# A change to a kernel

A Trainium2 kernel in raw Bass. Each change is traced through the code before it is run; then its result is given, and at the end why.

## The inputs

From the reference program:

~~~python
kernel_name = 'mk_seq_preln_d1_jaxref_r8_c82277'
_drawn_inputs = setup_inputs
def setup_inputs(seed: int=0):
    np.random.seed(seed)
    _w = jnp.asarray
    def _L0_attn_setup():
        import jax, jax.numpy as jnp
        import numpy as np
        D_ATT_IN = 128
        NUM_HEADS = 16
        D_Q = 64
        D_V = 64
        D_MODEL = 128
        def _trunc_normal(key, shape, std):
            return jax.random.truncated_normal(key, -3.0, 3.0, shape, dtype=jnp.float32) * std
        key = jax.random.key(seed)
        k_x, k_q, k_k, k_v, k_o = jax.random.split(key, 5)
        def init_w(k, out_f, in_f):
            s = np.sqrt(2.0 / (in_f + out_f))
            return _trunc_normal(k, (out_f, in_f), s)
        return {'in_features': jax.random.normal(k_x, (4, 256, D_ATT_IN), dtype=jnp.float32), 'w_q': init_w(k_q, NUM_HEADS * D_Q, D_ATT_IN), 'w_k': init_w(k_k, NUM_HEADS * D_Q, D_ATT_IN), 'w_v': init_w(k_v, NUM_HEADS * D_V, D_ATT_IN), 'w_o': init_w(k_o, D_MODEL, NUM_HEADS * D_V)}
    _L0_attn_in = _L0_attn_setup()
    def _L0_ffn_setup():
        import jax, jax.numpy as jnp
        import numpy as np
        E, K, D, H = (8, 2, 128, 256)
        B, S = (1, 128)
        def _grouped_swiglu(x_sorted, counts, w1, w2, w3):
            if hasattr(jax.lax, 'ragged_dot'):
                gs = counts.astype(jnp.int32)
                h = jax.nn.silu(jax.lax.ragged_dot(x_sorted, w1, gs)) * jax.lax.ragged_dot(x_sorted, w3, gs)
                return jax.lax.ragged_dot(h, w2, gs)
            pos = jnp.arange(x_sorted.shape[0])
            eid = jnp.searchsorted(jnp.cumsum(counts), pos, side='right')
            out = jnp.zeros((x_sorted.shape[0], w2.shape[-1]), x_sorted.dtype)
            for e in range(w1.shape[0]):
                xm = jnp.where((eid == e)[:, None], x_sorted, 0.0)
                he = jax.nn.silu(xm @ w1[e]) * (xm @ w3[e])
                out = out + he @ w2[e]
            return out
        key = jax.random.key(seed)
        k0, k1, k2, k3, k4 = jax.random.split(key, 5)
        sD = 1.0 / np.sqrt(D)
        sH = 1.0 / np.sqrt(H)
        return {'hidden_states': jax.random.normal(k0, (B, S, D), jnp.float32), 'gate_w': jax.random.normal(k1, (E, D), jnp.float32) * sD, 'w1': jax.random.normal(k2, (E, D, H), jnp.float32) * sD, 'w2': jax.random.normal(k3, (E, H, D), jnp.float32) * sH, 'w3': jax.random.normal(k4, (E, D, H), jnp.float32) * sD}
    _L0_ffn_in = _L0_ffn_setup()
    _d = {'L0_attn_in_features': _L0_attn_in['in_features'], 'L0_attn_w_q': _L0_attn_in['w_q'], 'L0_attn_w_k': _L0_attn_in['w_k'], 'L0_attn_w_v': _L0_attn_in['w_v'], 'L0_attn_w_o': _L0_attn_in['w_o'], 'L0_ffn_gate_w': _L0_ffn_in['gate_w'], 'L0_ffn_w1': _L0_ffn_in['w1'], 'L0_ffn_w2': _L0_ffn_in['w2'], 'L0_ffn_w3': _L0_ffn_in['w3']}
    _x0 = _d['L0_attn_in_features']
    _d['L0_attn_in_features'] = jax.random.normal(jax.random.fold_in(jax.random.key(seed), 1), (4, 1024, 128), dtype=_x0.dtype)
    del _x0
    return _d
def setup_inputs(seed=0):
    import zlib
    import numpy as np
    out = dict(_drawn_inputs(seed))
    spreads = {}
    factors = {}
    for name, (base, spread) in spreads.items():
        noise = np.random.default_rng([zlib.crc32(name.encode()), seed]).standard_normal(out[name].shape)
        drawn = base * np.exp(spread * noise) if base else spread * noise
        out[name] = jnp.asarray(drawn.astype(out[name].dtype))
    for name, factor in factors.items():
        out[name] = (out[name] * factor).astype(out[name].dtype)
    return out
~~~

## The kernel

This version passes the check below. Parts that the changes do not touch are left out, as marked.

~~~python
from contextlib import ExitStack
import numpy as np
import concourse.bass as bass
from concourse import mybir
P = 128
B, S, D = 4, 1024, 128
E, H, K = 8, 256, 2
F_ATT = 1024
EPS = 1e-5
N_TOK = B * S
QT = S // P
PAIR = 2
NU = PAIR * QT
N_TILES = B * QT
FC = F_ATT // P
GROUPS = [(a, 4) for a in range(0, N_TILES, 4)]
MOST = max(n for _, n in GROUPS)
NG = len(GROUPS)
HEAD, NEXT = 2, 4
# ... lines 20 to 25 stand in the diff
OUT_LANES = 2 * LANES
MOST_TILES = (K * N_TOK + E * (P - 1)) // P
NT = -(-MOST_TILES // LANES) * LANES
SPARE = NT - K * N_TOK // P
HALF = 4
ROWS_HALF = K * P * sum(n for _, n in GROUPS[:HALF + 1])
# ... lines 32 to 36 left out
assert (ROWS_HALF + E * (P - 1)) // P - NT0 <= NEAR
# ... lines 38 to 42 left out
IN_RANGE = "counts add up to K * N_TOK, and the expert number of a list entry is clamped to E - 1"
WIDE = H // P * D
# ... lines 45 to 54 left out
WRITE_AT = [67, 70]
def pieces(c):
    a, apart = CHUNKS[c]
# ... lines 58 to 67 stand in the diff
    ALU, ACT, AX = mybir.AluOpType, mybir.ActivationFunctionType, mybir.AxisListType
    ds = bass.ds
    xs = nc.dram_tensor("expert_rows", (XS_ROWS, ROW), f32, kind="Internal").ap()
    yb = nc.dram_tensor("choice_rows", (YB_ROWS, D), f32, kind="Internal").ap()
    ctx = ExitStack()
    with ctx:
        def sb(name, shape, dt=f32):
            return ctx.enter_context(nc.sbuf_tensor(name, shape, dt))
        def pb(name):
            return ctx.enter_context(nc.psum_tensor(name, [P, 512], f32))
        def sem(name):
            return ctx.enter_context(nc.semaphore(name))
        X = sb("X", [P, N_TILES, D])
        W = sb("W", [P, E * SET])
# ... lines 82 to 89 stand in the diff
        onesb = sb("onesb", [P, P], bf16)
        halves = sb("halves", [P, STAT1_GROUP])
        iota8 = sb("iota8", [P, E])
# ... lines 93 to 107 stand in the diff
        ve1, ve2 = sb("ve1", [P, N_TILES]), sb("ve2", [P, N_TILES])
# ... lines 109 to 115 stand in the diff
        newc, seen = sb("newc", [P, NG, E], bf16), sb("seen", [P, NG + 1, E], bf16)
        place = sb("place", [P, N_TILES, E])
        picked = sb("picked", [P, 2, MOST, K, E])
# ... lines 119 to 134 left out
        ysb, ydest = sb("ysb", [P, OUT_LANES, D]), sb("ydest", [P, OUT_LANES], u32)
        yf = XX[:, 0:ZF * K * FIN, :].rearrange("p (z k i) d -> p z k i d", z=ZF, k=K)
        pS = [ctx.enter_context(nc.psum_tensor(f"scores{i}", [P, 1024], f32)) for i in range(2)]
        pT, (pM, pO) = [pb("turned0"), pb("turned1")], [pb("mixed"), pb("weighed")]
        bank = [pS[0][:, 0:512], pS[0][:, 512:], pS[1][:, 0:512], pS[1][:, 512:], *pT, pM, pO]
        x_head, x_next, x_mid, x_tail = sem("x_head"), sem("x_next"), sem("x_mid"), sem("x_tail")
        wqk_lo_in, wqk_hi_in, wv_in, wo_in, gw_in, w_in = sem("wqk_lo_in"), sem("wqk_hi_in"), sem("wv_in"), sem("wo_in"), sem("gw_in"), sem("w_in")
# ... lines 142 to 147 stand in the diff
        xn_rdy, xx_mm, xx_ev, tl_mm, tl_ev = sem("xn_rdy"), sem("xx_mm"), sem("xx_ev"), sem("tl_mm"), sem("tl_ev")
        s_mm, max_rdy, p_rdy = sem("s_mm"), sem("max_rdy"), sem("p_rdy")
        pt_mm, pt_ev, pv_mm, rinv_rdy, x1_rdy = sem("pt_mm"), sem("pt_ev"), sem("pv_mm"), sem("rinv_rdy"), sem("x1_rdy")
        x2_rdy, top_rdy, topi_rdy = sem("x2_rdy"), sem("top_rdy"), sem("topi_rdy")
        dlog_rdy, elog_rdy, hot_rdy, chosen_rdy = sem("dlog_rdy"), sem("elog_rdy"), sem("hot_rdy"), sem("chosen_rdy")
        newc_rdy, seen_rdy, rank_mm, place_rdy, picked_rdy = sem("newc_rdy"), sem("seen_rdy"), sem("rank_mm"), sem("place_rdy"), sem("picked_rdy")
        esum_rdy, einv_rdy, row_rdy = sem("esum_rdy"), sem("einv_rdy"), sem("row_rdy")
        scattered = [sem(f"scattered{gr}") for gr in range(NG)]
        held = sem("held")
        listing, list_rdy, pad0_rdy, padded = sem("listing"), sem("list_rdy"), sem("pad0_rdy"), sem("padded")
        xt_in = [sem(f"xt_in{j}") for j in range(LANES)]
        y_out = [sem(f"y_out{q}") for q in range(OUT_LANES)]
        xT_mm, xT_rdy, h_mm, sil_rdy, g_rdy = sem("xT_mm"), sem("xT_rdy"), sem("h_mm"), sem("sil_rdy"), sem("g_rdy")
        Wt_rdy, y_mm, y_rdy = sem("Wt_rdy"), sem("y_mm"), sem("y_rdy")
        yf_in = [sem(f"yf_in{j}") for j in range(ZF)]
        sum0, sum1, out_done = sem("sum0"), sem("sum1"), sem("out_done")
# ... lines 164 to 166 left out
        def is_tile(u):
            return 0 <= u < N_TILES
        def blocks(u):
            return u % NU // PAIR + 1
        def keys_of(u):
            return u // NU * NU + u % PAIR, u
        def chunks(u):
            return sum(-(-blocks(v) // 4) for v in range(u))
        def token_tile(u):
            return u // NU * NU + (u % PAIR) * QT + u % NU // PAIR
        def group_at(s, lag):
            return next((gr for gr, (a, n) in enumerate(GROUPS) if a + n - 1 + lag == s), None)
        def wait(eng, semaphore, count):
# ... lines 180 to 188 stand in the diff
            return sum(has_tl(z) for z in range(-TV_LEAD, s + 1))
        def xx_apart(s):
            return s < N_TILES and (s < 0 or blocks(s) * P <= 512)
        def xx_bank(s):
            return pS[s % 2][:, 512:] if xx_apart(s) else pM[:, :]
        LAST_SLOT = N_TILES - 1 + LANES
        assert PLACE_LAG <= LANES
        FIRST_STORE = N_TILES + 3
        def product_bank(m, j):
            return pO if isinstance(m, int) and m == 0 else bank[6 + j % 2]
        block = ctx.enter_context(nc.Block())
        @block.sync
        def _(sp):
            xv = x.rearrange("b (i p) d -> p b i d", p=P)
            Xv = X[:, :, :].rearrange("p (b i) d -> p b i d", b=B)
            sp.dma_start(wo_sb, w_o).then_inc(wo_in, 16)
# ... lines 205 to 211 stand in the diff
                sp.dma_start(wk_sb[:, c:c + FC // 2, :], wkv[:, c:c + FC // 2, :]).then_inc(arrived, 16)
            for b in range(PAIR):
                sp.dma_start(Xv[:, b, HEAD:NEXT, :], xv[:, b, HEAD:NEXT, :]).then_inc(x_next, 16)
            for b in range(PAIR):
                sp.dma_start(Xv[:, b, NEXT:QT, :], xv[:, b, NEXT:QT, :]).then_inc(x_mid, 16)
            for b in range(PAIR, B):
                sp.dma_start(Xv[:, b, :, :], xv[:, b, :, :]).then_inc(x_tail, 16)
            for half, w in enumerate((w1, w3)):
                sp.dma_start(We[:, :, half * H:(half + 1) * H], w.rearrange("e p h -> p e h")).then_inc(w_in, 16)
            sp.dma_start(w2_sb[:, :].rearrange("p (e d) -> p e d", d=D),
                         w2.rearrange("e (t p) d -> p (e t) d", p=P)).then_inc(w_in, 16)
            sp.wait_ge(pads_rdy, N_PADS)
            sp.dma_start(xs[E * STRETCH:XS_ROWS, :].rearrange("(j p) c -> p j c", p=P),
                         padrows[:, E:, :]).then_inc(padded, 16)
            def load(m, pads=(), between=False):
                _, firsts = nc.values_load_multi_w_load_instructions(
                    row0[0:1, ds(m * LANES, LANES)], engines=[sp.engine], min_val=0, max_val=XS_ROWS - P,
                    skip_runtime_bounds_check_because=IN_RANGE)
                for j, r in enumerate(firsts):
                    if not isinstance(m, int) or m >= 1:
                        sp.wait_ge(y_rdy, m * LANES + j - LANES + 1)
                    sp.dma_start(xt[:, j, :], xs[ds(r, P), :]).then_inc(xt_in[j], 16)
                    for e in range(j, len(pads), LANES):
                        sp.dma_start(xs[ds(pads[e], P), :], padrows[:, e, :]).then_inc(padded, 16)
                    if between:
                        after_load(m * LANES + j)
            def rows_of(groups):
                for gr in groups:
                    sp.wait_ge(scattered[gr], 16 * K * GROUPS[gr][1])
            rows_of(range(HALF + 1))
            sp.wait_ge(list_rdy, 1)
            load(0)
            with sp.Fori(1, M0 - 1) as m:
                load(m)
            sp.wait_ge(pad0_rdy, 1)
            _, starts = nc.values_load_multi_w_load_instructions(
                pad0[0:1, :], engines=[sp.engine], min_val=0, max_val=XS_ROWS - P,
# ... lines 249 to 251 left out
            sp.wait_ge(padded, 16 * (E + 1))
            sp.wait_ge(list_rdy, 2)
            yv = yb[0:K * N_TOK, :].rearrange("(k c p i) d -> p k c i d", k=K, c=NF, i=FIN)
            def fetch(c):
                wait(sp, sum1, c - ZF + 1)
                for k in range(K):
                    sp.dma_start(yf[:, c % ZF, k, :, :], yv[:, k, c, :, :]).then_inc(yf_in[c % ZF], 16)
            def write(c):
                sp.wait_ge(sum1, c + 1)
                for n, z in pieces(c):
                    sp.dma_start(ov[:, n:n + z, :], X[:, n:n + z, :]).then_inc(out_done, 16)
            def after_load(t):
                if t == FETCH_AT[0]:
                    for q in range(OUT_LANES):
                        sp.wait_ge(y_out[q], 16 * len(range(q, NT0 + NEAR, OUT_LANES)))
# ... lines 267 to 276 left out
            for q in range(OUT_LANES):
                sp.wait_ge(y_out[q], 16 * len(range(q, NT, OUT_LANES)))
            for c in range(N_EARLY, NF):
                fetch(c)
            sp.wait_ge(out_done, 16 * sum(len(pieces(c)) for c in range(NF)))
        @block.gpsimd
        def _(pool):
            nc.gpsimd.memset(identf[:, :], 0.0).then_inc(const0, 1)
# ... lines 285 to 288 left out
            def rstd_1(u0):
                t = slice(u0, u0 + STAT1_GROUP)
                pool.wait_ge(ve1_rdy, u0 // STAT1_GROUP + 1)
                nc.gpsimd.tensor_tensor(rstd1[:, t], ve1[:, t], halves[:, :], ALU.pow).then_inc(rstd1_rdy, 1)
            def rstd_2(u):
                pool.wait_ge(ve2_rdy, u + 1)
                nc.gpsimd.tensor_tensor(rstd2[:, u:u + 1], ve2[:, u:u + 1], halves[:, 0:1],
                                        ALU.pow).then_inc(rstd2_rdy, 1)
# ... lines 297 to 301 left out
            def mask_constants():
# ... lines 303 to 308 left out
                nc.gpsimd.tensor_copy(identb[:, :], identf[:, :]).then_inc(consts, 1)
# ... lines 310 to 312 left out
            def routing_constants():
# ... lines 314 to 332 left out
                nc.gpsimd.memset(rows[:, :, :, D:ROW], 0.0).then_inc(pads_rdy, 1)
            def scatter(gr, u, k):
                if (u, k) == (GROUPS[gr][0], 0):
                    pool.wait_ge(row_rdy, gr + 1)
                nc.gpsimd.indirect_dma_start(
                    xs, bass.IndirectOffsetOnAxis(ap=slots[:, u, k:k + 1], axis=0),
                    rows[:, u % ROWS_RING, k, :], None).then_inc(scattered[gr], 16)
# ... lines 340 to 353 left out
            for s in range(LAST_SLOT + 1):
                u = s + STAT1_EARLY
                if is_tile(u) and u % STAT1_GROUP == STAT1_GROUP - 1:
                    rstd_1(u - STAT1_GROUP + 1)
                if waiting and is_tile(s):
                    pool.wait_ge(xx_ev, n_xx(s))
                    scatter(*waiting.pop(0))
                if is_tile(s - X1_LAG):
                    rstd_2(s - X1_LAG)
                gr = group_at(s, PLACE_LAG)
                if gr is not None:
                    a, n = GROUPS[gr]
                    waiting += [(gr, v, k) for v in range(a, a + n) for k in range(K)]
                if waiting and is_tile(s):
                    pool.wait_ge(pt_ev, chunks(s + 1))
                    scatter(*waiting.pop(0))
                if waiting and is_tile(s + 1) and blocks(s) > 4:
# ... lines 371 to 391 left out
        def _(pe):
            mm = nc.tensor.matmul
            def mixed_read(s):
                if has_tl(s - 1):
                    pe.wait_ge(tl_ev, n_tl(s - 1))
                else:
                    wait(pe, xx_ev, n_xx(s - 1))
                gr = group_at(s - 1, RANK_LAG)
                if gr is not None:
                    pe.wait_ge(place_rdy, gr + 1)
            def transposes(s):
                if xx_apart(s):
                    wait(pe, xx_ev, n_xx(s - 2))
# ... lines 405 to 418 stand in the diff
                for c in range(0, w, 512):
                    n = min(512, w - c) // P
                    first = k0 + PAIR * (c // P)
                    keys = XX[:, first:first + PAIR * (n - 1) + 1:PAIR, :]
                    mm(pS[u % 2][:, c:c + n * P], TL[:, u, 0:P], keys, start=True, stop=c + 512 < w)
                mm(pS[u % 2][:, w - P:w], identb[:, :], maskb[:, :], start=False, stop=True).then_inc(s_mm, 1)
            def projections(s):
                if xx_apart(s):
                    pe.wait_ge(xx_ev, n_xx(s))
                    mixed_read(s)
                else:
# ... lines 430 to 442 stand in the diff
                    n = chunks(u) + c
                    wait(pe, pt_ev, n - 1)
                    for kt in range(4 * c, min(4 * c + 4, blocks(u))):
                        i = nc.tensor.transpose(pT[n % 2][:, kt % 4 * P:(kt % 4 + 1) * P],
                                                Pr[:, u % 2, kt * P:(kt + 1) * P], identf[:, :])
                    i.then_inc(pt_mm, 1)
            def ranks(gr):
                a, n = GROUPS[gr]
                pe.wait_ge(chosen_rdy, gr + 1)
                wait(pe, seen_rdy, gr)
                pe.wait_ge(tl_ev, n_tl(a + n - 1 + RANK_LAG))
                R_ = pM[:, 0:n * E].rearrange("p (a e) -> p a e", a=n)
                if gr in (HALF, NG - 1):
                    pe.wait_ge(seen_rdy, gr + 1)
                    mm(pM[:, n * E:(n + 1) * E], onesb[:, :], seen[:, gr + 1, :], start=True, stop=True)
                mm(R_, onesb[:, :], seen[:, gr:gr + 1, :].to_broadcast([P, n, E]), start=True, stop=False)
                for b in range(n - 1):
                    mm(R_[:, b + 1:, :], onesb[:, :], chosen[:, a + b:a + b + 1, :].to_broadcast([P, n - 1 - b, E]),
                       start=False, stop=False)
# ... lines 462 to 491 stand in the diff
                if c == FC // 2:
                    pe.wait_ge(wqk_hi_in, 32)
                i = mm(pS[0][:, 0:P], wq_sb[:, c, :], wk_sb[:, c, :], start=c == 0, stop=c == FC - 1)
            i.then_inc(A_mm, 1)
# ... lines 496 to 502 stand in the diff
                nc.tensor.transpose(bank[j % 2][:, 0:P], xt[:, j, 0:D], identf[:, :]).then_inc(xT_mm, 1)
            def up(m, j):
# ... lines 505 to 507 left out
                for c in range(2 * H // P):
                    i = mm(bank[2 + j % RING][:, c * P:(c + 1) * P], Wt[:, j % RING, c * P:(c + 1) * P],
                           xT[:, j % 2, :], start=True, stop=True)
                i.then_inc(h_mm, 1)
            def down(m, j, w):
                t = m * LANES + j
                pe.wait_ge(g_rdy, t + 1)
                if not isinstance(m, int) or m > 0:
                    pe.wait_ge(y_rdy, t - 1)
# ... lines 517 to 523 stand in the diff
                           start=c == 0, stop=c == H // P - 1)
                i.then_inc(y_mm, 1)
            def weights_of(m):
# ... lines 527 to 530 left out
            def step(m, j, w):
# ... lines 532 to 534 left out
                if m_is_0 and has_xx(N_TILES + j):
# ... lines 536 to 539 left out
                    down(m + (j - 2) // LANES, (j - 2) % LANES, w[LIST0 + j - 2])
                if m_is_0 and has_tl(N_TILES + j):
                    projections(N_TILES + j)
                if m_is_0 and group_at(N_TILES + j, RANK_LAG) is not None:
                    ranks(group_at(N_TILES + j, RANK_LAG))
            for s in range(1 - XT_LEAD, N_TILES):
                if s > 1 - XT_LEAD:
                    transposes(s)
                if is_tile(s + S_LEAD):
                    scores(s + S_LEAD)
                if has_tl(s):
                    projections(s)
                if is_tile(s):
                    turn(s)
                if group_at(s, RANK_LAG) is not None:
                    ranks(group_at(s, RANK_LAG))
                if is_tile(s - PV_LAG):
                    weigh(s - PV_LAG)
# ... lines 558 to 580 left out
                step(M_TILES - 1, j, w)
            for j in range(LANES - 2, LANES):
                down(M_TILES - 1, j, w[LIST0 + j])
# ... lines 584 to 600 stand in the diff
                    w = (min(4 * c + 4, blocks(u)) - 4 * c) * P
                    act.wait_ge(pt_mm, n + 1)
                    copy(PT[:, u % 2, 4 * c * P:4 * c * P + w], pT[n % 2][:, 0:w], ACT.Copy).then_inc(pt_ev, 1)
            def exps(u):
                w = blocks(u) * P
                act.wait_ge(max_rdy, u + 1)
                copy(Pr[:, u % 2, 0:w], pS[u % 2][:, 0:w], ACT.Exp, bias=negmax[:, u:u + 1], scale=1.0,
# ... lines 608 to 613 left out
            def stage(m, j, w):
                copy(Wt[:, j % RING, :], W[:, ds(w * (SET // WIDE), SET)], ACT.Copy).then_inc(Wt_rdy, 1)
            def silu(m, j):
                act.wait_ge(h_mm, m * LANES + j + 1)
                copy(sil[:, j % RING, :], bank[2 + j % RING][:, 0:H], ACT.Silu).then_inc(sil_rdy, 1)
            def exp_logits(gr):
                a, n = GROUPS[gr]
                act.wait_ge(dlog_rdy, gr + 1)
                copy(elog[:, a:a + n, :], dlog[:, a:a + n, :], ACT.Exp).then_inc(elog_rdy, 1)
            for s in range(-XT_LEAD, LAST_SLOT + 1):
# ... lines 624 to 629 left out
                    for j in range(AHEAD):
                        stage(0, j, w[j])
                if s >= N_TILES:
# ... lines 633 to 642 stand in the diff
                    act.wait_ge(A_mm, 1)
                    copy(A_sb[:, :], pS[0][:, 0:P], ACT.Copy, scale=float(F_ATT) ** -0.5).then_inc(A_rdy, 1)
                if s >= N_TILES:
                    stage(*divmod(s - N_TILES + AHEAD, LANES), w[s - N_TILES + AHEAD])
                if has_tl(s):
                    out_tl(s)
                if is_tile(s):
# ... lines 650 to 657 stand in the diff
                    silu(m, j)
                    stage(m + (j + AHEAD) // LANES, (j + AHEAD) % LANES, w[j])
            act.wait_ge(list_rdy, 2)
# ... lines 661 to 670 left out
            for c in range(N_EARLY, NF):
                act.wait_ge(sum1, c + 1)
                for n, z in pieces(c):
                    act.dma_start(ov[:, n:n + z, :], X[:, n:n + z, :]).then_inc(out_done, 16)
        @block.vector
        def _(dve):
            v = nc.vector
            def stats1(u):
                v.bn_stats(bn1[:, u, :], X[:, token_tile(u), :]).then_inc(bn1_rdy, 1)
# ... lines 680 to 682 left out
            def variance1(u0):
                t = slice(u0, u0 + STAT1_GROUP)
                dve.wait_ge(mv1_rdy, u0 + STAT1_GROUP)
                v.tensor_scalar(ve1[:, t], mv1[:, t, 1], EPS, None, ALU.add).then_inc(ve1_rdy, 1)
            def norm1(u):
                dve.wait_ge(rstd1_rdy, u // STAT1_GROUP + 1)
# ... lines 689 to 694 stand in the diff
                                negate=True).then_inc(max_rdy, 1)
            def inverse(u):
                dve.wait_ge(p_rdy, u + 1)
                v.reciprocal(rinv[:, u:u + 1], rowsum[:, u:u + 1]).then_inc(rinv_rdy, 1)
            def attend(u):
                dve.wait_ge(rinv_rdy, u + 1)
# ... lines 701 to 706 stand in the diff
            def aggregate2(u):
                dve.wait_ge(bn2_rdy, u + 1)
                v.bn_aggr(mv2[:, u, :], bn2[:, u, :]).then_inc(mv2_rdy, 1)
            def variance2(u):
                dve.wait_ge(mv2_rdy, u + 1)
                v.tensor_scalar(ve2[:, u:u + 1], mv2[:, u, 1:2], EPS, None, ALU.add).then_inc(ve2_rdy, 1)
            def norm2(u):
                dve.wait_ge(rstd2_rdy, u + 1)
                gr = GROUPS_OF.get(u - ROWS_RING)
                if gr is not None and u - ROWS_RING == GROUPS[gr][0]:
                    dve.wait_ge(scattered[gr], 16 * K * GROUPS[gr][1])
                v.tensor_scalar(rows[:, u % ROWS_RING, :, 0:D],
# ... lines 719 to 729 stand in the diff
                dve.wait_ge(topi_rdy, a + n)
# ... lines 731 to 738 stand in the diff
                with nc.allow_low_precision("counts of at most 4"):
                    v.tensor_reduce(newc[:, gr, :], chosen[:, t, :].rearrange("p a e -> p e a"), AX.X,
# ... lines 741 to 746 stand in the diff
                if gr in (HALF, NG - 1):
                    link(v.tensor_copy(cnt[:, gr // (NG - 1), :], pM[0:1, n * E:(n + 1) * E]))
                v.tensor_tensor(place[:, a:a + n, :], pM[:, 0:n * E].rearrange("p (a e) -> p a e", a=n),
                                stretch0[:, :].unsqueeze(1).to_broadcast([P, n, E]), ALU.add).then_inc(place_rdy, 1)
            def place_rows(gr):
                a, n = GROUPS[gr]
                t = slice(a, a + n)
                r = slice(a % ROWS_RING, a % ROWS_RING + n)
                dve.wait_ge(place_rdy, gr + 1)
                v.tensor_tensor(picked[:, gr % 2, 0:n, :, :], hot[:, t, :, :],
                                place[:, t, :].unsqueeze(2).to_broadcast([P, n, K, E]),
                                ALU.mult).then_inc(picked_rdy, 1)
                dve.wait_ge(elog_rdy, gr + 1)
                v.tensor_reduce(esum[:, t], elog[:, t, :], AX.X, ALU.add).then_inc(esum_rdy, 1)
                for h in range(PAIR):
                    i0 = a % NU // PAIR
                    v.tensor_copy(rows[:, r.start + h:r.stop:PAIR, :, COL_DEST].bitcast(u32),
                                  dests[:, a // NU, h, i0:i0 + n // PAIR, :].bitcast(u32))
# ... lines 765 to 767 left out
                with nc.allow_low_precision("row numbers, exact in float32"):
                    v.tensor_reduce(slots[:, t, :], picked[:, gr % 2, 0:n, :, :], AX.X, ALU.add)
                dve.wait_ge(einv_rdy, gr + 1)
                v.tensor_tensor(rows[:, r, :, COL_W], elog[:, t, 0:K], einv[:, t].unsqueeze(2).to_broadcast([P, n, K]),
                                ALU.mult).then_inc(row_rdy, 1)
# ... lines 773 to 777 left out
            def whole_tiles(l, above):
                link(v.tensor_scalar(cnti[:, 0:l + 1, :], cnt[:, 0:l + 1, :], float(above), None, ALU.add))
# ... lines 780 to 782 left out
            def passed(n, segments, first):
# ... lines 784 to 786 left out
                v.tensor_tensor(past_, cum[:, 1:m + 1].unsqueeze(1).to_broadcast([1, n, m]),
                                iotat[:, 0:n].unsqueeze(2).to_broadcast([1, n, m]), ALU.is_le)
                link(v.tensor_tensor(jump[:, 0:m], first[:, 1:m + 1], first[:, 0:m], ALU.subtract))
                link(v.tensor_tensor(step[:, 0:m], jump[:, 0:m], new[:, 0:m], ALU.subtract))
                link(v.tensor_tensor(pasts_, past_, step[:, 0:m].unsqueeze(1).to_broadcast([1, n, m]), ALU.mult))
# ... lines 792 to 795 left out
            def places_of(t, first):
# ... lines 797 to 802 left out
                v.scalar_tensor_tensor(out=row0[:, t], in0=e_of[:, t], scalar=float(STRETCH), in1=r_of[:, t],
                                       op0=ALU.mult, op1=ALU.add).then_inc(list_rdy, 1)
# ... lines 805 to 819 left out
            def list_rest(part):
                t, segments = slice(NT0, NT), range(SEG)
                if part == 0:
                    v.tensor_tensor(pad0[:, :], cnt[:, 1, :], stretch0[0:1, :], ALU.add).then_inc(pad0_rdy, 1)
                    whole_tiles(1, P - 1)
                elif part == 1:
                    link(v.tensor_copy(base[:, E:SEG], ntf[:, 0, :]))
                    link(v.tensor_tensor(new[:, :], ntf[:, :, :].rearrange("p a e -> p (a e)"), base[:, 0:SEG],
                                         ALU.subtract))
                    link(v.tensor_tensor_scan(cum[:, 1:], new[:, :], zeros[:, :], 0.0, ALU.add, ALU.add))
# ... lines 830 to 833 left out
                else:
                    link(v.scalar_tensor_tensor(
                        out=e_of[:, t], in0=past[:, :].rearrange("p (t e) -> p t e", e=SEG)[:, :, E - 1],
                        scalar=float(-E), in1=e_of[:, t], op0=ALU.mult, op1=ALU.add))
# ... lines 838 to 841 left out
            def gated(m, j):
                dve.wait_ge(sil_rdy, m * LANES + j + 1)
                v.tensor_tensor(g[:, j % RING, :], sil[:, j % RING, :], bank[2 + j % RING][:, H:2 * H],
                                ALU.mult).then_inc(g_rdy, 1)
            def weighted(r, q):
# ... lines 847 to 851 left out
                v.tensor_scalar(ysb[:, q, :], product_bank(m, j)[:, 0:D], xt[:, j, COL_W:COL_W + 1], None,
                                ALU.mult).then_inc(y_rdy, 1)
# ... lines 854 to 864 left out
            def statistics(u0):
                for u in range(u0, u0 + STAT1_GROUP):
                    stats1(u)
# ... lines 868 to 881 stand in the diff
            statistics(2 * STAT1_GROUP)
            for s in range(-S_LEAD, LAST_SLOT + 1):
                u1, u2 = s + STAT1_EARLY, s - X1_LAG
                if s == ROUTE_LAG:
                    dve.wait_ge(pads_rdy, N_PADS)
                if s == NU - STAT1_EARLY:
                    dve.wait_ge(x_tail, 32)
                if is_tile(u2):
                    inverse(u2)
                if u1 >= STAT1_EARLY and is_tile(u1):
# ... lines 892 to 903 stand in the diff
                    maximum(s + S_LEAD)
                if u1 >= STAT1_EARLY and is_tile(u1) and u1 % STAT1_GROUP == STAT1_GROUP - 1:
                    variance1(u1 - STAT1_GROUP + 1)
                if is_tile(u2):
# ... lines 908 to 922 stand in the diff
                    places(group_at(s, PLACE_LAG))
                    place_rows(group_at(s, PLACE_LAG))
                part = s - (GROUPS[HALF][0] + GROUPS[HALF][1] - 1 + PLACE_LAG)
                if 0 <= part < N_PARTS:
                    list_full(part)
            pairs = X[:, :, :].rearrange("p (n t) d -> p n (t d)", t=2)
            def add_choice(c, k):
# ... lines 930 to 935 left out
                v.tensor_tensor(Xc, Xc, yf[:, c % ZF, k, :, :].rearrange("p (n t) d -> p n (t d)", t=2),
                                ALU.add).then_inc([sum0, sum1][k], 1)
# ... lines 938 to 956 left out
_OUT = (B, S, D)
# ... lines 958 to 970 left out
~~~

## The check

Each version is built for the chip and then run in the instruction-level simulator with its race detector on. The run must end, and the outputs must be finite and agree with the reference within bounds. A version can fail by a data race, a semaphore race, a deadlock, NaN or inf, wrong values, a read of memory that it has not written, or a refusal by the build. The simulator fills memory that was never written with NaN and refuses most reads of bytes that still belong to an earlier tile. The race detector takes semaphore waits and drains, with what follows from them, as order. Queue order serves between TensorE's matmuls and transposes, except in the row-tile case below; on another engine it does not order a compute instruction's write after an earlier compute instruction's read, whatever the distance. It also counts as data races, when nothing orders them, two engines on one PSUM bank and 32-partition quadrant, reads included; two matmuls from different row tiles of one tiling mode into one bank and quadrant; and two Pool instructions in which different Q7 cores both read or both write the same 16 partitions, the cores being counted from each operand's start partition. A wait on an engine's compute instruction covers its earlier compute instructions. Most reads of SBUF or PSUM bytes last written under another tensor's name are refused, padding included.

## Change 1, to the kernel above

~~~diff
--- before.py
+++ after.py
@@ -20,6 +20,7 @@
 ROWS_RING = 16
 GROUPS_OF = {a + n: gr for gr, (a, n) in enumerate(GROUPS) for n in range(GROUPS[gr][1])}
 ROW = D + 4
+VG = D + E
 COL_DEST, COL_W = D, D + 1
 STRETCH = N_TOK + P
 LANES = 8
@@ -58,10 +59,10 @@
     return [(a, FIN)] if apart == 2 else [(a, 2), (a + apart, 2)]
 XT_LEAD, TV_LEAD, S_LEAD = 3, 2, 1
 STAT1_GROUP, STAT1_EARLY = 4, 12
-WARM, WARM_ON = 5, 8
+WARM, WARM_ON = 5, 3
 NORM1_LEAD = 4
-PV_LAG, X1_LAG, NORM2_LAG, X2T_LAG, L_LAG, TOP_LAG = 1, 2, 3, 4, 4, 4
-ROUTE_LAG, RANK_LAG, PLACE_LAG = 4, 5, 5
+PV_LAG, X1_LAG, NORM2_LAG = 1, 2, 3
+ROUTE_LAG, RANK_LAG, PLACE_LAG = 2, 3, 3
 def build(nc, x, w_q, w_k, w_v, w_o, gate_w, w1, w2, w3, out):
     f32, bf16 = mybir.dt.float32, mybir.dt.bfloat16
     i32, u32 = mybir.dt.int32, mybir.dt.uint32
@@ -82,8 +83,10 @@
         We = W[:, :].rearrange("p (e c) -> p e c", e=E)
         Wt = sb("Wt", [P, RING, SET])
         w2_sb = sb("w2_sb", [P, E * WIDE])
-        A_sb, M_sb = sb("A_sb", [P, P]), sb("M_sb", [P, P])
-        gw_sb, gwT = sb("gw_sb", [E, D]), sb("gwT", [P, E])
+        A_sb, M_sb = sb("A_sb", [P, P]), sb("M_sb", [P, VG + E])
+        gw_sb, gwc = sb("gw_sb", [E, D]), sb("gwc", [E, D])
+        gsum, gmean = sb("gsum", [E, 1]), sb("gmean", [E, 1])
+        sd1, xg, logit = sb("sd1", [P, N_TILES]), sb("xg", [P, N_TILES, E]), sb("logit", [P, N_TILES, E])
         identf, identb = sb("identf", [P, P]), sb("identb", [P, P], bf16)
         maskb = sb("maskb", [P, P], bf16)
         before = sb("before", [P, P], bf16)
@@ -93,15 +96,16 @@
         stretch0 = sb("stretch0", [P, E])
         dests = sb("dests", [P, B // PAIR, PAIR, QT, K])
         xn = sb("xn", [P, 4, D])
-        XX = sb("XX", [P, N_TILES + 4, P])
-        TL = sb("TL", [P, N_TILES + L_LAG + TV_LEAD, 2 * P + E])
-        first = (NU + L_LAG + TV_LEAD) * (2 * P + E)
+        XX = sb("XX", [P, N_TILES, P])
+        TL = sb("TL", [P, N_TILES, P + VG])
+        first = N_TILES * (P + VG) - 4 * F_ATT
+        assert first >= (NU - TV_LEAD) * (P + VG)
         TLf = TL[:, :, :].rearrange("p t c -> p (t c)")
         wq_sb, wk_sb, wo_sb, wv_sb = (TLf[:, first + n * F_ATT:first + (n + 1) * F_ATT] for n in range(4))
         wq_sb, wk_sb, wv_sb = (w.rearrange("p (c d) -> p c d", c=FC) for w in (wq_sb, wk_sb, wv_sb))
         Pr = sb("Pr", [P, 2, S])
         PT = sb("PT", [P, 2, S])
-        woT = PT[:, 0, 0:FC * P].rearrange("p (c q) -> p c q", c=FC)
+        woT = PT[:, :, :].rearrange("p z c -> p (z c)")[:, 0:FC * VG].rearrange("p (c q) -> p c q", c=FC)
         negmax, rowsum, rinv = (sb(n, [P, N_TILES]) for n in ("negmax", "rowsum", "rinv"))
         bn1, bn2 = sb("bn1", [P, N_TILES, 6]), sb("bn2", [P, N_TILES, 6])
         mv1, mv2 = sb("mv1", [P, N_TILES, 2]), sb("mv2", [P, N_TILES, 2])
@@ -109,7 +113,7 @@
         rstd1, rstd2 = sb("rstd1", [P, N_TILES]), sb("rstd2", [P, N_TILES])
         rows = sb("rows", [P, ROWS_RING, K, ROW])
         top, topi = sb("top", [P, N_TILES, 8]), sb("topi", [P, N_TILES, 8], u32)
-        dlog, elog = sb("dlog", [P, N_TILES, 8]), sb("elog", [P, N_TILES, 8])
+        dtop, dlog, elog = (sb(n, [P, N_TILES, 8]) for n in ("dtop", "dlog", "elog"))
         esum, einv = sb("esum", [P, N_TILES]), sb("einv", [P, N_TILES])
         hot = sb("hot", [P, N_TILES, K, E], bf16)
         chosen = sb("chosen", [P, N_TILES, E], bf16)
@@ -142,6 +146,8 @@
         const0, ident_rdy, consts, pads_rdy = sem("const0"), sem("ident_rdy"), sem("consts"), sem("pads_rdy")
         A_mm, woT_mm, M_mm, gwT_mm = sem("A_mm"), sem("woT_mm"), sem("M_mm"), sem("gwT_mm")
         A_rdy, M_rdy, gwT_rdy = sem("A_rdy"), sem("M_rdy"), sem("gwT_rdy")
+        gsum_rdy, gmean_rdy, gwc_rdy, wg_mm, wg_rdy = sem("gsum_rdy"), sem("gmean_rdy"), sem("gwc_rdy"), sem("wg_mm"), sem("wg_rdy")
+        sd1_rdy, logit_rdy, dtop_rdy = sem("sd1_rdy"), sem("logit_rdy"), sem("dtop_rdy")
         woT_lo_rdy, woT_hi_rdy = sem("woT_lo_rdy"), sem("woT_hi_rdy")
         bn1_rdy, mv1_rdy, ve1_rdy, rstd1_rdy = sem("bn1_rdy"), sem("mv1_rdy"), sem("ve1_rdy"), sem("rstd1_rdy")
         bn2_rdy, mv2_rdy, ve2_rdy, rstd2_rdy = sem("bn2_rdy"), sem("mv2_rdy"), sem("ve2_rdy"), sem("rstd2_rdy")
@@ -180,9 +186,9 @@
             if count > 0:
                 eng.wait_ge(semaphore, count)
         def has_xx(s):
-            return is_tile(s + XT_LEAD) or is_tile(s - X2T_LAG)
+            return is_tile(s + XT_LEAD)
         def has_tl(s):
-            return is_tile(s + TV_LEAD) or is_tile(s - L_LAG)
+            return is_tile(s + TV_LEAD)
         def n_xx(s):
             return sum(has_xx(z) for z in range(-XT_LEAD, s + 1))
         def n_tl(s):
@@ -205,7 +211,6 @@
             for b in range(PAIR):
                 sp.dma_start(Xv[:, b, 0:HEAD, :], xv[:, b, 0:HEAD, :]).then_inc(x_head, 16)
             sp.dma_start(wv_sb, w_v.rearrange("(p c) i -> p c i", p=P)).then_inc(wv_in, 16)
-            sp.dma_start(gw_sb[:, :], gate_w).then_inc(gw_in, 16)
             wqv, wkv = (w.rearrange("(p c) i -> p c i", p=P) for w in (w_q, w_k))
             for c, arrived in ((0, wqk_lo_in), (FC // 2, wqk_hi_in)):
                 sp.dma_start(wq_sb[:, c:c + FC // 2, :], wqv[:, c:c + FC // 2, :]).then_inc(arrived, 16)
@@ -405,14 +410,9 @@
                 else:
                     mixed_read(s)
                 to = xx_bank(s)
-                u, v = s + XT_LEAD, s - X2T_LAG
-                if is_tile(u):
-                    pe.wait_ge(xn_rdy, u + 1)
-                    i = nc.tensor.transpose(to[:, 0:P], xn[:, u % 4, :], identf[:, :])
-                if is_tile(v):
-                    pe.wait_ge(x2_rdy, v + 1)
-                    i = nc.tensor.transpose(to[:, P:2 * P], rows[:, v % ROWS_RING, 0, 0:D], identf[:, :])
-                i.then_inc(xx_mm, 1)
+                u = s + XT_LEAD
+                pe.wait_ge(xn_rdy, u + 1)
+                nc.tensor.transpose(to[:, 0:P], xn[:, u % 4, :], identf[:, :]).then_inc(xx_mm, 1)
             def scores(u):
                 pe.wait_ge(tl_ev, n_tl(u - TV_LEAD))
                 k0, w = keys_of(u)[0], blocks(u) * P
@@ -430,13 +430,9 @@
                     pe.wait_ge(xx_ev, n_xx(s))
                     if not has_xx(s):
                         mixed_read(s)
-                u, v = s + TV_LEAD, s - L_LAG
-                if is_tile(u):
-                    mm(pM[:, 0:P], A_sb[:, :], XX[:, u, :], start=True, stop=True)
-                    i = mm(pM[:, P:2 * P], XX[:, u, :], M_sb[:, :], start=True, stop=True)
-                if is_tile(v):
-                    i = mm(pM[:, 2 * P:2 * P + E], XX[:, N_TILES + v % 4, :], gwT[:, :], start=True, stop=True)
-                i.then_inc(tl_mm, 1)
+                u = s + TV_LEAD
+                mm(pM[:, 0:P], A_sb[:, :], XX[:, u, :], start=True, stop=True)
+                mm(pM[:, P:P + VG + E], XX[:, u, :], M_sb[:, :], start=True, stop=True).then_inc(tl_mm, 1)
             def turn(u):
                 pe.wait_ge(p_rdy, u + 1)
                 for c in range(chunks(u + 1) - chunks(u)):
@@ -462,30 +458,35 @@
                 mm(R_, before[:, :], chosen[:, a:a + n, :], start=False, stop=True).then_inc(rank_mm, 1)
             def weigh(u):
                 pe.wait_ge(pt_ev, chunks(u + 1))
-                wait(pe, x1_rdy, u)
+                wait(pe, logit_rdy, u)
                 for kt in range(blocks(u)):
-                    i = mm(pO[:, 0:D], PT[:, u % 2, kt * P:(kt + 1) * P], TL[:, keys_of(u)[0] + PAIR * kt, P:2 * P],
+                    i = mm(pO[:, 0:VG], PT[:, u % 2, kt * P:(kt + 1) * P], TL[:, keys_of(u)[0] + PAIR * kt, P:],
                            start=kt == 0, stop=kt == blocks(u) - 1)
                 i.then_inc(pv_mm, 1)
             pe.wait_ge(ident_rdy, 1)
             for _ in range(WARM):
                 mm(pM[:, 0:P], identf[:, :], identf[:, :], start=True, stop=True)
+            pe.wait_ge(gwc_rdy, 1)
+            nc.tensor.transpose(pO[:, 0:E], gwc[:, :], identf[0:E, 0:E]).then_inc(gwT_mm, 1)
             pe.wait_ge(wo_in, 16)
             wo_c = wo_sb.rearrange("p (q c) -> p c q", c=FC)
             for c in range(FC):
                 nc.tensor.transpose(pT[c // 4][:, c % 4 * P:(c % 4 + 1) * P], wo_c[:, c, :],
                                     identf[:, :]).then_inc(woT_mm, 1)
+            pe.wait_ge(gwT_rdy, 1)
+            for c in range(FC):
+                i = mm(pM[:, 2 * P + c * E:2 * P + (c + 1) * E], wo_c[:, c, :], M_sb[:, VG:], start=True, stop=True)
+            i.then_inc(wg_mm, 1)
             for _ in range(WARM_ON):
                 mm(pM[:, 0:P], identf[:, :], identf[:, :], start=True, stop=True)
             pe.wait_ge(wv_in, 16)
             pe.wait_ge(woT_lo_rdy, 1)
+            pe.wait_ge(wg_rdy, 1)
             for c in range(FC):
                 if c == FC // 2:
                     pe.wait_ge(woT_hi_rdy, 1)
-                i = mm(pS[1][:, 0:P], wv_sb[:, c, :], woT[:, c, :], start=c == 0, stop=c == FC - 1)
+                i = mm(pS[1][:, 0:VG], wv_sb[:, c, :], woT[:, c, :], start=c == 0, stop=c == FC - 1)
             i.then_inc(M_mm, 1)
-            pe.wait_ge(gw_in, 16)
-            nc.tensor.transpose(pO[:, 0:E], gw_sb[:, :], identf[0:E, 0:E]).then_inc(gwT_mm, 1)
             transposes(-XT_LEAD)
             pe.wait_ge(wqk_lo_in, 32)
             for c in range(FC):
@@ -496,7 +497,6 @@
             transposes(1 - XT_LEAD)
             pe.wait_ge(A_rdy, 1)
             pe.wait_ge(M_rdy, 1)
-            pe.wait_ge(gwT_rdy, 1)
             pe.wait_ge(consts, N_CONST)
             def turn_x(m, j):
                 pe.wait_ge(xt_in[j], 16 * (m + 1))
@@ -517,7 +517,7 @@
                 else:
                     wait(pe, y_rdy, t)
                     if t == 0:
-                        pe.wait_ge(x1_rdy, N_TILES)
+                        pe.wait_ge(logit_rdy, N_TILES)
                 for c in range(H // P):
                     i = mm(product_bank(m, j)[:, 0:D], g[:, j % RING, c * P:(c + 1) * P],
                            w2_sb[:, ds(w + c * D, D)],
@@ -584,17 +584,16 @@
         @block.scalar
         def _(act):
             copy = nc.scalar.activation
+            act.dma_start(gw_sb[:, :], gate_w).then_inc(gw_in, 16)
             def out_xx(s):
-                u, v = s + XT_LEAD, s - X2T_LAG
                 act.wait_ge(xx_mm, n_xx(s))
-                to = [u] * is_tile(u) + [N_TILES + v % 4] * is_tile(v)
-                lo = 0 if is_tile(u) else P
-                copy(XX[:, to[0]:to[-1] + 1:max(to[-1] - to[0], 1), :],
-                     xx_bank(s)[:, lo:lo + len(to) * P].rearrange("p (a b) -> p a b", b=P), ACT.Copy).then_inc(xx_ev, 1)
+                copy(XX[:, s + XT_LEAD, :], xx_bank(s)[:, 0:P], ACT.Copy).then_inc(xx_ev, 1)
             def out_tl(s):
+                u = s + TV_LEAD
                 act.wait_ge(tl_mm, n_tl(s))
-                lo, hi = 0 if is_tile(s + TV_LEAD) else 2 * P, 2 * P + E if is_tile(s - L_LAG) else 2 * P
-                copy(TL[:, s + TV_LEAD, lo:hi], pM[:, lo:hi], ACT.Copy).then_inc(tl_ev, 1)
+                copy(TL[:, u, :], pM[:, 0:P + VG], ACT.Copy)
+                act.wait_ge(sd1_rdy, u // STAT1_GROUP + 1)
+                copy(xg[:, u, :], pM[:, P + VG:P + VG + E], ACT.Copy, scale=sd1[:, u:u + 1]).then_inc(tl_ev, 1)
             def out_pt(u):
                 for c in range(chunks(u + 1) - chunks(u)):
                     n = chunks(u) + c
@@ -633,10 +632,13 @@
                     silu(0, s - N_TILES)
                 if s == -XT_LEAD:
                     act.wait_ge(woT_mm, FC)
-                    copy(woT[:, FC // 2:, :].rearrange("p c q -> p (c q)"), pT[1][:, :],
+                    copy(woT[:, FC // 2:, 0:P], pT[1][:, :].rearrange("p (c q) -> p c q", q=P),
                          ACT.Copy).then_inc(woT_hi_rdy, 1)
+                    act.wait_ge(wg_mm, 1)
+                    copy(woT[:, :, P:], pM[:, 2 * P:2 * P + FC * E].rearrange("p (c e) -> p c e", e=E),
+                         ACT.Copy).then_inc(wg_rdy, 1)
                     act.wait_ge(M_mm, 1)
-                    copy(M_sb[:, :], pS[1][:, 0:P], ACT.Copy).then_inc(M_rdy, 1)
+                    copy(M_sb[:, 0:VG], pS[1][:, 0:VG], ACT.Copy).then_inc(M_rdy, 1)
                 if has_xx(s):
                     out_xx(s)
                 if s == -XT_LEAD:
@@ -650,8 +652,8 @@
                     out_pt(s)
                 if is_tile(s + S_LEAD):
                     exps(s + S_LEAD)
-                if group_at(s, ROUTE_LAG) is not None:
-                    exp_logits(group_at(s, ROUTE_LAG))
+                if group_at(s, PLACE_LAG) is not None:
+                    exp_logits(group_at(s, PLACE_LAG))
             with act.Fori(1, M0 - 1) as m:
                 w = weights_of(m, LANES)
                 for j in range(LANES):
@@ -689,6 +691,10 @@
                 wait(dve, xx_mm, n_xx(u - 4 - XT_LEAD) if u >= 4 else 0)
                 v.tensor_scalar(xn[:, u % 4, :], X[:, token_tile(u), :], mv1[:, u, 0:1], rstd1[:, u:u + 1],
                                 ALU.subtract, ALU.mult).then_inc(xn_rdy, 1)
+            def spread1(u0):
+                t = slice(u0, u0 + STAT1_GROUP)
+                dve.wait_ge(rstd1_rdy, u0 // STAT1_GROUP + 1)
+                v.tensor_tensor(sd1[:, t], ve1[:, t], rstd1[:, t], ALU.mult).then_inc(sd1_rdy, 1)
             def maximum(u):
                 dve.wait_ge(s_mm, u + 1)
                 v.tensor_reduce(negmax[:, u:u + 1], pS[u % 2][:, 0:blocks(u) * P], AX.X, ALU.max,
@@ -701,6 +707,9 @@
                 dve.wait_ge(pv_mm, u + 1)
                 v.scalar_tensor_tensor(out=X[:, token_tile(u), :], in0=pO[:, 0:D], scalar=rinv[:, u:u + 1],
                                        in1=X[:, token_tile(u), :], op0=ALU.mult, op1=ALU.add).then_inc(x1_rdy, 1)
+            def gate(u):
+                v.scalar_tensor_tensor(out=logit[:, u, :], in0=pO[:, P:VG], scalar=rinv[:, u:u + 1],
+                                       in1=xg[:, u, :], op0=ALU.mult, op1=ALU.add).then_inc(logit_rdy, 1)
             def stats2(u):
                 dve.wait_ge(x1_rdy, u + 1)
                 v.bn_stats(bn2[:, u, :], X[:, token_tile(u), :]).then_inc(bn2_rdy, 1)
@@ -719,11 +728,11 @@
                                 X[:, token_tile(u):token_tile(u) + 1, :].to_broadcast([P, K, D]),
                                 mv2[:, u, 0:1], rstd2[:, u:u + 1], ALU.subtract, ALU.mult).then_inc(x2_rdy, 1)
             def top_values(u):
-                dve.wait_ge(tl_ev, n_tl(u + L_LAG))
-                v.max(top[:, u, :], TL[:, u + L_LAG + TV_LEAD, 2 * P:]).then_inc(top_rdy, 1)
+                dve.wait_ge(logit_rdy, u + 1)
+                v.max(top[:, u, :], logit[:, u, :]).then_inc(top_rdy, 1)
             def top_experts(u):
                 dve.wait_ge(top_rdy, u + 1)
-                v.max_index(topi[:, u, :], top[:, u, :], TL[:, u + L_LAG + TV_LEAD, 2 * P:]).then_inc(topi_rdy, 1)
+                v.max_index(topi[:, u, :], top[:, u, :], logit[:, u, :]).then_inc(topi_rdy, 1)
             def route(gr):
                 a, n = GROUPS[gr]
                 t = slice(a, a + n)
@@ -731,8 +740,8 @@
                 v.tensor_tensor(hot[:, t, :, :], topi[:, t, 0:K].unsqueeze(3).to_broadcast([P, n, K, E]),
                                 iota8[:, :].unsqueeze(1).unsqueeze(1).to_broadcast([P, n, K, E]),
                                 ALU.is_equal).then_inc(hot_rdy, 1)
-                v.tensor_tensor(dlog[:, t, :], top[:, t, :], top[:, t, 0:1].to_broadcast([P, n, 8]),
-                                ALU.subtract).then_inc(dlog_rdy, 1)
+                v.tensor_tensor(dtop[:, t, :], top[:, t, :], top[:, t, 0:1].to_broadcast([P, n, 8]),
+                                ALU.subtract).then_inc(dtop_rdy, 1)
                 dve.wait_ge(hot_rdy, gr + 1)
                 v.tensor_tensor(chosen[:, t, :], hot[:, t, 0, :], hot[:, t, 1, :], ALU.add).then_inc(chosen_rdy, 1)
                 dve.wait_ge(chosen_rdy, gr + 1)
@@ -741,6 +750,13 @@
                                     ALU.add).then_inc(newc_rdy, 1)
                 dve.wait_ge(newc_rdy, gr + 1)
                 v.tensor_tensor(seen[:, gr + 1, :], seen[:, gr, :], newc[:, gr, :], ALU.add).then_inc(seen_rdy, 1)
+            def spread(gr):
+                a, n = GROUPS[gr]
+                t = slice(a, a + n)
+                dve.wait_ge(rstd2_rdy, a + n)
+                dve.wait_ge(dtop_rdy, gr + 1)
+                v.tensor_tensor(dlog[:, t, :], dtop[:, t, :], rstd2[:, t].unsqueeze(2).to_broadcast([P, n, 8]),
+                                ALU.mult).then_inc(dlog_rdy, 1)
             def places(gr):
                 a, n = GROUPS[gr]
                 dve.wait_ge(rank_mm, gr + 1)
@@ -868,14 +884,21 @@
                 for u in range(u0, u0 + STAT1_GROUP):
                     aggregate1(u)
                 variance1(u0)
+            dve.wait_ge(gw_in, 16)
+            v.tensor_reduce(gsum[:, :], gw_sb[:, :], AX.X, ALU.add).then_inc(gsum_rdy, 1)
+            dve.wait_ge(gsum_rdy, 1)
+            v.tensor_scalar(gmean[:, :], gsum[:, :], 1.0 / D, None, ALU.mult).then_inc(gmean_rdy, 1)
+            dve.wait_ge(gmean_rdy, 1)
+            v.tensor_scalar(gwc[:, :], gw_sb[:, :], gmean[:, 0:1], None, ALU.subtract).then_inc(gwc_rdy, 1)
+            dve.wait_ge(gwT_mm, 1)
+            v.tensor_copy(M_sb[:, VG:], pO[:, 0:E]).then_inc(gwT_rdy, 1)
             dve.wait_ge(woT_mm, FC // 2)
-            v.tensor_copy(woT[:, 0:FC // 2, :].rearrange("p c q -> p (c q)"), pT[0][:, :]).then_inc(woT_lo_rdy, 1)
+            v.tensor_copy(woT[:, 0:FC // 2, 0:P], pT[0][:, :].rearrange("p (c q) -> p c q", q=P)).then_inc(woT_lo_rdy, 1)
             dve.wait_ge(x_head, 32)
             statistics(0)
             for u in range(NORM1_LEAD):
                 norm1(u)
-            dve.wait_ge(gwT_mm, 1)
-            v.tensor_copy(gwT[:, :], pO[:, 0:E]).then_inc(gwT_rdy, 1)
+            spread1(0)
             dve.wait_ge(x_next, 32)
             statistics(STAT1_GROUP)
             dve.wait_ge(x_mid, 32)
@@ -892,12 +915,15 @@
                     stats1(u1)
                 if is_tile(u2):
                     attend(u2)
+                    gate(u2)
                 if u1 >= STAT1_EARLY and is_tile(u1):
                     aggregate1(u1)
                 if is_tile(u2):
                     stats2(u2)
                 if s >= 0 and is_tile(s + NORM1_LEAD):
                     norm1(s + NORM1_LEAD)
+                    if (s + NORM1_LEAD) % STAT1_GROUP == 0:
+                        spread1(s + NORM1_LEAD)
                 if is_tile(u2):
                     aggregate2(u2)
                 if is_tile(s + S_LEAD):
@@ -908,15 +934,17 @@
                     variance2(u2)
                 if is_tile(s - NORM2_LAG):
                     norm2(s - NORM2_LAG)
+                if group_at(s, PLACE_LAG) is not None:
+                    spread(group_at(s, PLACE_LAG))
                 if s == N_TILES:
                     for j in range(2):
                         out_x(0, j)
                 if s >= N_TILES:
                     tile_step(0, s - N_TILES)
-                if is_tile(s - TOP_LAG):
-                    top_values(s - TOP_LAG)
-                if is_tile(s - TOP_LAG):
-                    top_experts(s - TOP_LAG)
+                if is_tile(s - ROUTE_LAG):
+                    top_values(s - ROUTE_LAG)
+                if is_tile(s - ROUTE_LAG):
+                    top_experts(s - ROUTE_LAG)
                 if group_at(s, ROUTE_LAG) is not None:
                     route(group_at(s, ROUTE_LAG))
                 if group_at(s, PLACE_LAG) is not None:
~~~

### Trace

1. The hunks, in order.
- `VG = D + E` = 136. WARM_ON goes 8→3. X2T_LAG, L_LAG and TOP_LAG go; ROUTE/RANK/PLACE become 2/3/3.
- M_sb is [P,144]; gwT goes. New: gwc, gsum, gmean, sd1, xg, logit, dtop.
- XX has 32 tiles, TL is [P,32,264], `first` moves, and woT is 8×136 columns over both halves of PT. New semaphores follow.
- `has_xx` is `is_tile(s + 3)`, `has_tl` is `is_tile(s + 2)`. The gate_w load moves to the scalar queue.
- PE: transposes, projections and weigh (136 columns, waits logit_rdy) change, and the start has gwc transpose, wg matmuls in pM and warm matmuls in pM.
- ACT: out_xx, out_tl (plus xg), the wg copy from pM, and exp_logits at PLACE_LAG.
- DVE: centred gate weights, spread1, gate, top on logit, and spread.

2. Weights aliased in TL. `first` = 32·264 − 4096 = 4352, against (16 − 2)·264 = 3696, so the assert holds. Tile 16 spans 4224..4487 and is the first TL tile to touch weight bytes. It is written at s = 14. ACT passed A_mm and M_mm at s = −3, before that, so those bytes are dead. woT ends at column 1088 of PT's 2048, and PT is first rewritten by out_pt(0), after M_mm. Closed.

3. Gate algebra. wo_c is [model dim, q] and M_sb[:,136:144] is gwc transposed, so `mm(..., wo_c[:, c, :], M_sb[:, VG:])` gives Wo-transposed times the gate, [q,E] for each c. M_mm then yields 136 columns. In projections the last 8 columns give xn·gwc. sd1 = ve1·rstd1 is the square root of the variance plus EPS, so xg = (x − mean)·gwc = x·gwc, since each row of gwc sums to zero. The logit lacks only the positive factor rstd2, which spread applies before Exp. The values are right.

4. Start order for gwc. ACT loads gw_sb, DVE waits `gw_in` 16, and gsum, gmean and gwc are chained by waits. PE waits gwc_rdy, transposes into pO and increments gwT_mm; DVE copies to M_sb and increments gwT_rdy; PE waits on it before the wg matmuls. The chain has no cycle. The pO read is complete before weigh writes pO. M_sb columns 0:136 come from ACT and 136:144 from DVE, disjoint. Closed.

5. The wg values in pM. The PE lines are:
`i = mm(pM[:, 2 * P + c * E:...], ..., start=True, stop=True)` eight times, `i.then_inc(wg_mm, 1)`, then
`for _ in range(WARM_ON): mm(pM[:, 0:P], identf, identf, ...)` three times.
ACT runs `act.wait_ge(wg_mm, 1)` and `copy(woT[:, :, P:], pM[:, 2 * P:2 * P + FC * E]...)`, then increments wg_rdy.
Question: what keeps the warm matmuls off the copy? The increment sits on the eighth wg matmul, before the warm ones. PE's next waits are wv_in, woT_lo_rdy and wg_rdy, and all stand after the warm loop. ACT waits on nothing from the warm matmuls. Columns 0:128 and 256:320 differ, but pM is one 512-float bank and both accesses span all four quadrants. The Trainium skill's PSUM page says that TensorE writing and ScalarE reading one bank and quadrant collide even at disjoint columns, and that the guard has to be by bank. Nothing orders these two accesses in either direction. Before the change nobody read pM at this point, so the warm loop was harmless. This is a bank race in the first microseconds.

6. out_tl. sd1_rdy for u = 0 needs spread1(0), which follows norm1(0..3) before the loop. For u = 4 (s = 2) it needs 2, and DVE gives it at s = 0. For u = 28 (s = 26) it needs 8, given at DVE s = 24. tl_ev is on the second copy and covers the first, so PE cannot rewrite pM early. Closed.

7. gate(u) reads xg without its own wait. attend waits `pv_mm` u + 1, weigh waited pt_ev, and out_pt(u) follows out_tl(u − 2) on ACT, so the xg write is covered. weigh's wait on logit_rdy u covers both DVE reads of pO. Closed.

8. Lags. Group 0 (tiles 0..3): route at s = 5, ranks, spread and places at s = 6. norm2(3) at s = 6 already needs rstd2_rdy 4, the same count as spread. exp_logits waits dlog_rdy, and DVE issues spread before place_rows waits elog_rdy. No cycle is visible.

9. Tail of the PE loop. `for s in range(1 - XT_LEAD, N_TILES)` with `if s > 1 - XT_LEAD: transposes(s)` is unchanged and has no has_xx guard. At s = 28, u = 31, which is fine. At s = 29, u = 32 and `pe.wait_ge(xn_rdy, u + 1)` asks for 33. DVE calls norm1 four times at the start and then for tiles 4..31: 32 increments in all. Could a guard stand inside `transposes`? Its body is printed: `if xx_apart(s)`, else mixed_read, `to`, `u`, wait, transpose. None does. Before, `if is_tile(u)` skipped this wait. PE therefore stops at s = 29 for good: scores are done, but projections(29), turn(29) and the rest never run. The step for s ≥ 32 has its own has_xx guard, but it is never reached.

10. Legality. The transpose of gwc uses identf[0:E,0:E] over 8 partitions, and projections write 144 columns from 128 to 272 in one bank. The gate has one PSUM input. xg's scale is a [P,1] operand. Nothing here is refused.

11. Weighing. Two faults stand. The hang in step 9 is certain whatever the schedule, but comes at slot 29. The bank race in step 5 is unordered on every schedule and is met during start-up, before the first tile. With the detector on during the run, the race should be reported first; a detector that reported only at the end would leave the hang as the visible result. The forecast is a data race on pM between the warm matmuls and ScalarE's copy of the wg columns, with the hang behind it.

Verdict before the run: it fails with a data race (chance of passing: 2 in 100).

### Result

The version failed with a data race.

~~~text
PsumBankConflict: PSUM bank conflict (core 0): Activation READ(mixed) and the earlier PE WRITE(mixed) both use PSUM bank 6, partitions 0-31, and nothing orders them: the earlier instruction is PE instruction #25 and engine Activation is only synchronized with PE instructions through #22.
Prior Instruction I-1339 :  PE Matmult out=[dt.float32@mixed_set:[[512, 128], [1, 128]]] in=[dt.float32@identf_set:[[128, 128], [1, 128]], dt.float32@identf_set:[[128, 128], [1, 128]]] start_tensor_calc=True stop_tensor_calc=True tile_size=(128, 128) tile_position=(0, 0) 
Current Instruction I-3315 : ACT Activation wait:S[wg_mm]>=1 out=[dt.float32@PT_set+128:[[2048, 128], [136, 8], [1, 8]]] in=[dt.float32@mixed_set+256:[[512, 128], [1, 64]], 0, 1, 0] func=ActivationFunctionType.Copy  update:S[wg_rdy]++1
~~~

## Trying a fix

Step 5 found this: PE #25 is the third WARM_ON matmul in bank 6, #22 the eighth wg matmul, which wg_mm signals, and the Activation reads mixed_set+256. The warm matmuls must precede that signal. Step 9's wait for xn_rdy 33 needs a has_xx guard too.

~~~diff
--- before.py
+++ after.py
@@ -474,10 +474,10 @@
                 nc.tensor.transpose(pT[c // 4][:, c % 4 * P:(c % 4 + 1) * P], wo_c[:, c, :],
                                     identf[:, :]).then_inc(woT_mm, 1)
+            for _ in range(WARM_ON):
+                mm(pM[:, 0:P], identf[:, :], identf[:, :], start=True, stop=True)
             pe.wait_ge(gwT_rdy, 1)
             for c in range(FC):
                 i = mm(pM[:, 2 * P + c * E:2 * P + (c + 1) * E], wo_c[:, c, :], M_sb[:, VG:], start=True, stop=True)
             i.then_inc(wg_mm, 1)
-            for _ in range(WARM_ON):
-                mm(pM[:, 0:P], identf[:, :], identf[:, :], start=True, stop=True)
             pe.wait_ge(wv_in, 16)
             pe.wait_ge(woT_lo_rdy, 1)
@@ -544,5 +544,5 @@
                     ranks(group_at(N_TILES + j, RANK_LAG))
             for s in range(1 - XT_LEAD, N_TILES):
-                if s > 1 - XT_LEAD:
+                if s > 1 - XT_LEAD and has_xx(s):
                     transposes(s)
                 if is_tile(s + S_LEAD):
~~~

All three warm matmuls now come before the one that increments wg_mm, and the next PE write to pM stands after the wait for wg_rdy, so bank 6 is guarded both ways. The guard ends transposes at s = 28, with 32 increments, and projections(29) still calls mixed_read. No wait gains a cycle. The remaining risk lies in left-out lines that relied on the old lags or tail, and in routing choices that rounding could flip. Chance of passing: 77 in 100.

The patched version passed the check.

The run passed, so the bank conflict is gone. It confirms the two hunks together; neither was tested alone, and the patched version was not run on a chip. The patch cures the fault by order: the three warm matmuls now precede the increment that ScalarE waits for. It gives up only their place after the wg products, where they could overlap ScalarE's copy. All of change 1's new arithmetic and lags stay.

## Why change 1 failed

The deciding rule is that two engines must be ordered per PSUM bank and quadrant, not per column; it comes from the Trainium skill's PSUM page and the check. Before the change, ScalarE's first read of `pM` was in `out_tl`, which waits for `tl_mm`, and PE increments that only after the warm matmuls.

A chip can be harmed: where the accesses overlap in time, that page gives a `PSUM_COLLISION` error and mostly wrong data for the reader. No run on a chip shows whether they overlap there.

The trace in hindsight. The trace's forecast was right, and step 5 decided it.

Step 9 is false in a detail: "scores are done". At s = 29 `transposes(s)` stands before `scores(s + S_LEAD)`, so only scores through tile 29 were issued; tiles 30 and 31 were not.

Its main finding recounts correctly: `xn_rdy` gets 4 + 28 = 32 increments against a wait for 33. That hang was never run alone. The patched version does not have it, because the call is now under `has_xx(s)`.

The result settles step 11's doubt over which fault is reported first.

To carry over. When a new ScalarE or VectorE read of a PSUM bank waits on one matmul's increment, check every later TensorE write into that bank and quadrant, dummy warm-up matmuls at other columns included, up to TensorE's next wait for that reader.
